# A change to a kernel

A Trainium2 kernel in raw Bass. Each change is traced through the code before it is run; then its result is given, and at the end why.

## The inputs

The reference program's inputs, by name, type and shape:

~~~text
x: float32 [16, 512, 640]
ctx_2048: float32 [16, 512, 1024]
L0_xattn_to_q_w: float32 [640, 640]
L0_xattn_to_k_w: float32 [1024, 640]
L0_xattn_to_v_w: float32 [1024, 640]
L0_xattn_to_k_object_w: float32 [1024, 640]
L0_xattn_to_v_object_w: float32 [1024, 640]
L0_xattn_to_k_others_w: float32 [1024, 640]
L0_xattn_to_v_others_w: float32 [1024, 640]
L0_xattn_to_k_ip_w: float32 [1024, 640]
L0_xattn_to_v_ip_w: float32 [1024, 640]
L0_xattn_to_out_w: float32 [640, 640]
L0_xattn_to_out_b: float32 [640]
~~~

## The kernel

This version passes the check below. Parts that the changes do not touch are left out, as marked.

~~~python
import math
from collections import namedtuple
from contextlib import ExitStack
import concourse.bass as bass
from concourse import mybir
ALU = mybir.AluOpType
ACT = mybir.ActivationFunctionType
AX_X = mybir.AxisListType.X
F32 = mybir.dt.float32
F32R = mybir.dt.float32r
BATCH = 16
TOK = 512
# ... lines 13 to 16 left out
QC = CH // P
CC = CTX // P
HPU = P // HD
# ... lines 20 to 24 left out
HI, LO = 0, 1
PASSES = ((HI, HI), (HI, LO), (LO, HI))
# ... lines 27 to 30 left out
TXT_ROWS = ((0, 384), (384, 768), (768, 1024), (1024, 1232))
TXT = len(TXT_BATCHES)
V_TXT = (2, 3, 0, 1)
RUNS = TXT + BATCH
S_COLS = CH // 2
N_SM = BATCH * N_OBJ
SM = N_OBJ + N_OTH
KR = 5
K_COLS = SM + IPN
CH2, CC2 = CH // 2, CC // 2
OPS = 7
A11, A12, S4, A22, S1, S2, S3 = range(OPS)
B11, B21, B22, T4, T1, T2, T3 = range(OPS)
PRODUCT_ORDER = (0, 5, 6, 4, 1, 3, 2)
OP_PARTS = ((B11, B22), (B22, T4), (T4, OPS))
V_TILES = 3
TILE_PAIRS = V_TILES + BATCH // 2 * V_TILES
def v_tiles(n):
# ... lines 49 to 58 stand in the diff
PAIRS = HPU * QT // 2
ITEMS = HPU * KT
DUOS = ITEMS // 2
ROWS_S = 3 * HD
TURN = 2 * GROUPS * HPU
ROWS_ST = ROWS_S + 2 * GROUPS
BLOCKS = ((HI, HI), (LO, HI), (HI, LO))
IP = GROUPS - 1
# ... lines 67 to 81 stand in the diff
Y_LATE = {k: (2 * k, min(2 * k + 2, PRODUCTS)) for k in range(STEPS)}
Attention = namedtuple("Attention", "sync_ops pool_ops pe_ops act_ops dve_ops wq wq_raw xs x_raw s_ps st_ps om_ps "
                                    "from_second_packs from_values")
Projections = namedtuple("Projections", "sync scalar vector gpsimd tensor")
SyncOps = namedtuple("SyncOps", "load_rows pack_keys pack_queries first_values first_lse rest")
PoolOps = namedtuple("PoolOps", "copy_rows less_max rest")
PeOps = namedtuple("PeOps", "queries scores rest")
ActOps = namedtuple("ActOps", "rows rest")
DveOps = namedtuple("DveOps", "set_rows keep_queries rows rest")
def attention(nc, d):
    def sem(name):
        return nc.alloc_semaphore(name)
    def at(name, shape, dt, offset):
        return nc.alloc_sbuf_tensor_at(name, shape, dt, offset=offset)
    def size(shape):
        return 4 * math.prod(shape[1:])
    def below(name, shape, dt):
        nonlocal top
        top -= size(shape)
        return at(name, shape, dt, top)
    def above(name, shape, dt):
        nonlocal low
        low += size(shape)
        return at(name, shape, dt, low - size(shape))
    pack, values_shape = [P, HPU, TOK], [P, KT, P]
    top, low = nc.sbuf_usable_end // P * P, -(-nc.sbuf_base // P) * P
    x_raw = at("xs_raw", [P, QC, TOK], F32, top - QC * TOK * 4)
    xs = below("xs", [P, 2, QC, TOK], F32R)
    wq_raw = at("wq_raw", [P, QC, CH], F32, top - QC * CH * 4)
    wq = below("wq", [P, 2, QC, CH], F32R)
    negmax = below("negmax", [P, VR, GROUPS, HPU, QT], F32)
    sums = below("sums", [P, VR, GROUPS, HPU, QT], F32)
    logs = below("logs", [P, GROUPS, HPU, QT], F32)
    neglse = below("neglse", [P, GROUPS, HPU, QT], F32)
    neglse2 = below("neglse2", [P, QT, 2, GROUPS, HPU], F32R)
    lse_t = below("lse_t", [P, P], F32R)
    q_out = below("q_out", [P, 2, TOK], F32R)
    small = below("small", [P, HPU * QT, SMALL], F32)
    q_first, k_first = below("qpack0", pack, F32R), below("kpack0", pack, F32R)
    q_second, k_second = below("qpack1", pack, F32R), below("kpack1", pack, F32R)
# ... lines 122 to 130 stand in the diff
    probs = above("probs", [P, PR, TOK], F32)
    heads = above("heads", [P, HR, 2, TOK], F32R)
    out = above("out", [P, OR, TOK], F32)
    bias = above("bias", [P, QC], F32)
    s_ps = nc.alloc_psum_tensor("s_ps", [P, 2, 2, 512], F32)
    st_ps = nc.alloc_psum_tensor("st_ps", [P, 2, 512], F32)
    om_ps = nc.alloc_psum_tensor("om_ps", [P, 2, 512], F32)
    o_ps, m_ps = om_ps[:, 0, :], om_ps[:, 1, :]
    const_in = sem("const_in")
    wo_in = [sem(f"wo_in{c}") for c in range(QC)]
    x_in = [sem(f"x_in{c}") for c in range(QC)]
    w_hi, w_lo = sem("w_hi"), sem("w_lo")
    x_hi, x_lo = sem("x_hi"), sem("x_lo")
    x_read = sem("x_read")
    rows_in, rows_set = sem("rows_in"), sem("rows_set")
    q_acc, q_hi, q_lo = sem("q_acc"), sem("q_hi"), sem("q_lo")
    q_packed = [sem(f"q_packed{r}") for r in range(QKR)]
    k_packed = [sem(f"k_packed{r}") for r in range(QKR)]
    v_in = [sem(f"v_in{r}") for r in range(VR)]
    s_done = sem("s_done")
    s_max = sem("s_max")
    s_exp = sem("s_exp")
    row_max = sem("row_max")
    sm_sub = sem("sm_sub")
    sm_exp = sem("sm_exp")
    sm_sum = sem("sm_sum")
    ln_done = sem("ln_done")
    lse_step = sem("lse_step")
    lse_turned = sem("lse_turned")
    lse_packed = [sem(f"lse_packed{r}") for r in range(QKR)]
    st_done = sem("st_done")
    p_done = sem("p_done")
    pv_done = sem("pv_done")
    o_hi, o_lo = sem("o_hi"), sem("o_lo")
    y_done = sem("y_done")
    y_added = sem("y_added")
    res_in = [sem(f"res_in{r}") for r in range(OR)]
    res_last = [sem(f"res_last{c}") for c in range(QC)]
    y_last = sem("y_last")
    y_out = [sem(f"y_out{r}") for r in range(OR)]
    def unit(u):
# ... lines 172 to 181 stand in the diff
        return m_ps if w in (LAST - 1, UNITS - 1) or w < LAST else s_ps[:, 1 - (w - LAST) // 2, (w - LAST) % 2, :]
    def output_rows(w):
        return out[:, w % OR, :] if w < LAST else x_raw[:, w - LAST, :]
    def small_groups(h):
        s = small[:, QT * PARTS[h][0]:QT * PARTS[h][1], :]
        return s[:, :, 0:N_TXT], s[:, :, N_TXT:SMALL].rearrange("p w (g n) -> p w g n", g=2)
    def small_stats(tile, u, h):
        s = tile[:, u % VR, :, PARTS[h][0]:PARTS[h][1], :].rearrange("p g j t -> p (j t) g")
        return s[:, :, 0], s[:, :, 1:IP]
    def over_keys(stats, n):
        dims = len(stats.shape)
        return stats.unsqueeze(dims).to_broadcast([*stats.shape, n])
    small_rows = small[ROWS_S:ROWS_ST, :, :].rearrange("p w n -> p (w n)")[:, 0:TOK]
    def sync_ops(sp):
        def block_rows(u):
            return u // QC, slice(u % QC * P, (u % QC + 1) * P)
        def load_x(m, chunks):
            for c in chunks:
                if c < QC - 1:
                    sp.wait_ge(x_read, (m // QC - 1) * (QC - 1) + c + 1)
                else:
                    sp.wait_ge(q_acc, m)
                sp.dma_start(x_raw[:, c, :], d["xT"][m // QC, c * P:(c + 1) * P, :]).then_inc(x_in[c], 16)
        def pack_keys(u):
            r, (b, cols) = u % QKR, block_rows(u)
            if u >= QKR:
                sp.wait_ge(st_done, DUOS * (u - QKR + 1))
            for n, (_, part) in enumerate(BLOCKS):
                sp.dma_start(kpack[r][n * HD:(n + 1) * HD, :, :].bitcast(F32),
                             d["kT"][b, part, cols, :].rearrange("(j c) t -> c j t", c=HD)).then_inc(k_packed[r], 16)
        def pack_queries(u):
            r = u % QKR
            if u >= QKR:
                sp.wait_ge(st_done, DUOS * (u - QKR + 1))
            sp.wait_ge(q_lo, u + 1)
            for n, (part, _) in enumerate(BLOCKS):
                sp.dma_start(qpack[r][n * HD:(n + 1) * HD, :, :].bitcast(F32), q_out[:, part, :].bitcast(F32)).then_inc(q_packed[r], 16)
        def pack_lse(u):
            sp.wait_ge(lse_turned, u + 1)
            for b in range(QT):
                rows = qpack[u % QKR][ROWS_S:ROWS_ST, :, :].bitcast(F32).rearrange("c j (t b i) -> c j t b i", t=QT, b=QT)
                sp.dma_start(rows[:, :, :, b, :], lse_t[b * TURN:(b + 1) * TURN, :].bitcast(F32)
                             .rearrange("c (t i) -> c t i", t=QT)).then_inc(lse_packed[u % QKR], 16)
        def load_values(u):
            r, (b, cols) = u % VR, block_rows(u)
            if u >= VR:
                sp.wait_ge(pv_done, KT * (u - VR + 1))
            row = 0
            for g, n in (("txt", N_TXT), ("obj", N_OBJ), ("oth", N_OTH), ("rest", REST)):
                sp.dma_start(vt[r][row:row + n, 0, :], d[f"v_{g}_rows"][b * n:(b + 1) * n, cols]).then_inc(v_in[r], 16)
                row += n
            sp.dma_start(vt[r][:, 1:KT, :], d["v_ip_rows"][b, :, cols].rearrange("(t p) n -> p t n", p=P))\
                .then_inc(v_in[r], 16)
        def load_residual(w):
            b, rows = block_rows(w)
            if w >= OR:
                sp.wait_ge(y_out[w % OR], 16 * (use(w, OR) - 1))
            sp.dma_start(out[:, w % OR, :], d["xT"][b, rows, :]).then_inc(res_in[w % OR], 16)
        def store_output(w):
            b, rows = block_rows(w)
            sp.wait_ge(y_added, w + 1)
            sp.dma_start(d["yT"][b, rows, :], output_rows(w)).then_inc(y_out[w % OR] if w < LAST else y_last, 16)
        def load_last_residuals():
            sp.wait_ge(q_acc, UNITS)
            for w in range(LAST, UNITS):
                b, rows = block_rows(w)
                sp.dma_start(output_rows(w), d["xT"][b, rows, :]).then_inc(res_last[w - LAST], 16)
        def first_values():
            load_values(0)
            load_values(1)
        def first_lse():
# ... lines 253 to 283 stand in the diff
            for r in range(OR):
                sp.wait_ge(y_out[r], 16 * len(range(r, LAST, OR)))
            sp.wait_ge(y_last, 16 * QC)
        return SyncOps(load_rows, pack_keys, pack_queries, first_values, first_lse, rest)
    def pool_ops(pool):
        def copy_rows(r):
            pool.wait_ge(rows_set, r)
            pool.wait_ge(sm_sub, 4 if r < FIRST - 1 else 4 * (FIRST - 2))
            nc.gpsimd.tensor_copy(kpack[r][ROWS_S:ROWS_ST, :, :],
                                  kpack[0][ROWS_S:ROWS_ST, :, :].bitcast(F32)).then_inc(rows_set, 1)
            pool.wait_ge(rows_set, r + 1)
        def split_wo(c):
            pool.wait_ge(wo_in[c], 16)
            nc.gpsimd.tensor_copy(wo[:, HI, c, :], wo_raw[:, c, :]).then_inc(w_hi, 1)
            pool.wait_ge(w_hi, c + 1)
            nc.gpsimd.tensor_tensor(wo[:, LO, c, :], wo_raw[:, c, :], wo[:, HI, c, :].bitcast(F32),
                                    ALU.subtract).then_inc(w_lo, 1)
        def split_x(m, c):
            pool.wait_ge(x_in[c], 16 * (m // QC))
            nc.gpsimd.tensor_copy(xs[:, HI, c, :], x_raw[:, c, :]).then_inc(x_hi, 1)
            pool.wait_ge(x_hi, m - QC + c + 1)
            nc.gpsimd.tensor_tensor(xs[:, LO, c, :], x_raw[:, c, :], xs[:, HI, c, :].bitcast(F32),
                                    ALU.subtract).then_inc(x_lo, 1)
        def less_max(u, h):
            txt, two = small_groups(h)
            m_txt, m_two = small_stats(negmax, u, h)
# ... lines 310 to 328 stand in the diff
            j, t0, n, r = p // 2, 2 * (p % 2), PAIRS * u + p, u % QKR
            if p == 0:
                pe.wait_ge(q_packed[r], 16 * len(BLOCKS) * use(u, QKR))
# ... lines 332 to 337 stand in the diff
                                        kpack[r][0:ROWS_S, j, :], start=True, stop=True)
            last.then_inc(s_done, 1)
        def scores_t(u, duo):
            r, n = u % QKR, DUOS * u + duo
            if duo == 0:
                pe.wait_ge(lse_packed[r], 16 * QT * use(u, QKR))
                if u < QKR:
                    pe.wait_ge(rows_set, u + 1)
            if u >= LATE and duo > 0:
                pe.wait_ge(p_done, n - 1)
            elif n > 0:
                pe.wait_ge(p_done, n)
            if u == LATE and duo == 1:
                pe.wait_ge(s_exp, PAIRS * UNITS)
            for z in range(2):
                kt, j = (2 * duo + z) // HPU, (2 * duo + z) % HPU
                last = nc.tensor.matmul(transposed(u, duo)[:, z, :], kpack[r][0:ROWS_ST, j, kt * P:(kt + 1) * P],
                                        qpack[r][0:ROWS_ST, j, :], start=True, stop=True)
            last.then_inc(st_done, 1)
        def values(u, kt):
            r = u % VR
            if kt == 0:
                pe.wait_ge(v_in[r], 16 * 5 * use(u, VR))
                if u > 0:
                    pe.wait_ge(o_lo, u)
            pe.wait_ge(p_done, DUOS * u + HPU // 2 * (kt + 1))
            for j in range(HPU):
                last = nc.tensor.matmul(o_ps[j * HD:(j + 1) * HD, :], vt[r][:, kt, j * HD:(j + 1) * HD],
                                        probs[:, (ITEMS * u + HPU * kt + j) % PR, :], start=(kt == 0), stop=(kt == KT - 1))
            last.then_inc(pv_done, 1)
        def queries(u, products):
            if products[0] == 0:
                if unit(u - Y_LAG):
                    pe.wait_ge(y_added, u - Y_LAG + 1)
                elif u > 0:
                    pe.wait_ge(q_lo, u)
            cols = slice(u % QC * P, (u % QC + 1) * P)
            for n in products:
                c, (pw, px) = n // len(PASSES), PASSES[n % len(PASSES)]
                if u > 0 and u % QC == 0 and n % len(PASSES) == 0:
                    pe.wait_ge(x_lo, u - QC + c + 1)
                last = nc.tensor.matmul(m_ps[:, :], wq[:, pw, c, cols], xs[:, px, c, :], start=(n == 0),
                                        stop=(n == PRODUCTS - 1))
                if u % QC == QC - 1 and n % len(PASSES) == len(PASSES) - 1 and c < QC - 1:
                    last.then_inc(x_read, 1)
            if products[-1] == PRODUCTS - 1:
                last.then_inc(q_acc, 1)
        def output(w, products):
# ... lines 386 to 392 stand in the diff
                    pe.wait_ge(y_added, w)
# ... lines 394 to 399 stand in the diff
                last.then_inc(y_done, 1)
        def output_upto_last(w):
            pe.wait_ge(o_lo, UNITS - 1)
            if w in (LAST + 2, LAST + 3):
                pe.wait_ge(p_done, DUOS * UNITS)
            if w == UNITS - 1:
                pe.wait_ge(y_added, LAST)
            for n in range(PRODUCTS - len(PASSES)):
                z, (pw, po) = n // len(PASSES), PASSES[n % len(PASSES)]
                nc.tensor.matmul(product_bank(w), wo[:, pw, z, (w - LAST) * P:(w - LAST + 1) * P],
                                 heads[:, (LAST + z) % HR, po, :], start=(n == 0), stop=False)
        def output_last(w):
            pe.wait_ge(o_lo, UNITS)
            for n, (pw, po) in enumerate(PASSES):
# ... lines 414 to 460 stand in the diff
                output_last(w)
        return PeOps(queries, scores, rest)
    def act_ops(act):
        def prob(u, duo):
            x = 2 * duo
            act.wait_ge(st_done, DUOS * u + duo + 1)
            kt_done = KT * u + (x + 1 - PR) // HPU + 1
            if kt_done > 0:
                act.wait_ge(pv_done, kt_done)
            at = (ITEMS * u + x) % PR
# ... lines 471 to 477 stand in the diff
                                            bias=negmax[:, r, IP, j, t:t + 1],
                                            accum_out=sums[:, r, IP, j, t:t + 1])
            last.then_inc(s_exp, 1)
        def small_exp(u, h):
            act.wait_ge(sm_sub, 4 * u + 2 * (h + 1))
            part = small[:, QT * PARTS[h][0]:QT * PARTS[h][1], :]
            nc.scalar.activation(part, part, ACT.Exp).then_inc(sm_exp, 1)
        def logs_of(u):
            act.wait_ge(sm_sum, 4 * u + 4)
            act.wait_ge(s_exp, PAIRS * (u + 1))
# ... lines 488 to 515 stand in the diff
            nc.vector.tensor_copy(kpack[0][ROWS_S:ROWS_ST, :, :],
                                  small_rows.unsqueeze(1).to_broadcast([2 * GROUPS, HPU, TOK])).then_inc(rows_set, 1)
        def pair_max(u, p):
            j, t0, n, r = p // 2, 2 * (p % 2), PAIRS * u + p, u % VR
            dve.wait_ge(s_done, n + 1)
            nc.vector.tensor_reduce(negmax[:, r, IP, j, t0:t0 + 2], s_ps[:, n % 2, :, SMALL:TOK], AX_X, ALU.max,
                                    negate=True).then_inc(s_max, 1)
            for h, (first, _) in enumerate(PARTS):
                if p == 2 * first and u > 0:
                    dve.wait_ge(sm_sum, 4 * (u - 1) + 2 + 2 * h)
            if n == 0:
                dve.wait_ge(rows_set, 1)
            w = j * QT + t0
            nc.vector.tensor_copy(small[:, w:w + 2, :], s_ps[:, n % 2, :, 0:SMALL]).then_inc(s_max, 1)
        def small_max(u, h):
            txt, two = small_groups(h)
            m_txt, m_two = small_stats(negmax, u, h)
            dve.wait_ge(s_max, 2 * PAIRS * u + 2 * PAIRS_UPTO[h])
            nc.vector.tensor_reduce(m_txt, txt, AX_X, ALU.max, negate=True).then_inc(row_max, 1)
            nc.vector.tensor_reduce(m_two, two, AX_X, ALU.max, negate=True).then_inc(row_max, 1)
        def small_sums(u, h):
            txt, two = small_groups(h)
            s_txt, s_two = small_stats(sums, u, h)
            dve.wait_ge(sm_exp, 2 * u + h + 1)
            nc.vector.tensor_reduce(s_txt, txt, AX_X, ALU.add).then_inc(sm_sum, 1)
            nc.vector.tensor_reduce(s_two, two, AX_X, ALU.add).then_inc(sm_sum, 1)
        def neg_lse(u):
            hi, lo = (neglse2[:, :, part, :, :].rearrange("p t g j -> p g j t") for part in (HI, LO))
            dve.wait_ge(ln_done, u + 1)
            nc.vector.tensor_tensor(neglse[:, :, :, :], negmax[:, u % VR, :, :, :], logs[:, :, :, :],
                                    ALU.subtract).then_inc(lse_step, 1)
            dve.wait_ge(lse_step, 3 * u + 1)
            nc.vector.tensor_copy(hi, neglse[:, :, :, :]).then_inc(lse_step, 1)
            dve.wait_ge(lse_step, 3 * u + 2)
            nc.vector.tensor_tensor(lo, neglse[:, :, :, :], hi.bitcast(F32), ALU.subtract).then_inc(lse_step, 1)
        def turn_lse(u):
            dve.wait_ge(lse_step, 3 * u + 3)
            if u > 0:
                dve.wait_ge(lse_packed[(u - 1) % QKR], 16 * QT * use(u - 1, QKR))
            nc.vector.transpose(lse_t[:, :].bitcast(F32).rearrange("c (t i) -> c t i", t=QT), neglse2[:, :, :, :, :].bitcast(F32).rearrange("p t a g j -> p t (a g j)")).then_inc(lse_turned, 1)
        def keep_queries(u):
            dve.wait_ge(q_acc, u + 1)
            if u > 0:
                dve.wait_ge(q_packed[(u - 1) % QKR], 16 * len(BLOCKS) * use(u - 1, QKR))
            nc.vector.tensor_scalar(q_out[:, HI, :], m_ps[:, :], SCALE, None, ALU.mult).then_inc(q_hi, 1)
            dve.wait_ge(q_hi, u + 1)
            nc.vector.scalar_tensor_tensor(out=q_out[:, LO, :], in0=m_ps[:, :], scalar=SCALE,
                                           in1=q_out[:, HI, :].bitcast(F32), op0=ALU.mult,
                                           op1=ALU.subtract).then_inc(q_lo, 1)
        def heads_hi(u):
            dve.wait_ge(pv_done, KT * (u + 1))
            if u >= HR:
                dve.wait_ge(y_done, (u - HR) // QC * QC + QC)
            nc.vector.tensor_copy(heads[:, u % HR, HI, :], o_ps[:, :]).then_inc(o_hi, 1)
        def heads_lo(u):
            dve.wait_ge(o_hi, u + 1)
            nc.vector.tensor_tensor(heads[:, u % HR, LO, :], o_ps[:, :], heads[:, u % HR, HI, :].bitcast(F32),
                                    ALU.subtract).then_inc(o_lo, 1)
        def add_output(w):
            if w == 0:
                dve.wait_ge(const_in, 16)
            dve.wait_ge(y_done, w + 1)
            if w < LAST:
                dve.wait_ge(res_in[w % OR], 16 * use(w, OR))
            else:
                dve.wait_ge(res_last[w - LAST], 16)
# ... lines 582 to 605 stand in the diff
                neg_lse(m - 3)
# ... lines 607 to 621 stand in the diff
    att = d["attention"] = attention(nc, d)
    wq, wq_raw, xs, x_raw = att.wq, att.wq_raw, att.xs, att.x_raw
    v_ps, k_ps, t_ps = att.s_ps, att.st_ps, att.om_ps
    def sem(name):
        return nc.alloc_semaphore(name)
    def at(name, shape, dt, offset):
        return nc.alloc_sbuf_tensor_at(name, shape, dt, offset=offset)
    def size(*shape):
        return 4 * math.prod(shape)
    def both(name, shape, offset):
        return at(name, shape, F32R, offset), at(f"{name}_raw", shape, F32, offset)
    base, end = -(-nc.sbuf_base // P) * P, nc.sbuf_usable_end // P * P
    w_size, c_size, ops_size = size(2, CC, CH), size(2, CC, IPN), size(2, OPS, CC2, P)
    in_w2 = base
    in_c0 = in_w2 + w_size
    in_k_out = in_c0 + c_size
    in_k_small = in_k_out + -(-size(KR, 2, K_COLS) // P) * P
    in_c1 = in_k_small + size(2, QC, 2 * N_SM)
# ... lines 640 to 749 left out
    for run in range(TXT):
        ORDER += [("k", run, m) for m in range(QC)]
        ORDER += {1: [("s", 0, 0)], 2: [("s", 1, 0)], 3: [("t", 0, 0)]}.get(run, [])
# ... lines 753 to 756 left out
    for run in range(TXT, RUNS):
        ORDER += [("k", run, m) for m in range(QC)]
        ORDER += {TXT + 1: [("s", 2, 0)], TXT + 2: [("s", 3, 0)]}.get(run, [])
# ... lines 760 to 789 left out
    NUMBER = {piece: n for n, piece in enumerate(piece for step in ORDER for piece in SPLITS.get(step, ()))}
# ... lines 791 to 802 left out
    def first_step(n):
        return (n + PAIRS + STEPS - 2) // STEPS, (n + PAIRS + STEPS - 2) % STEPS
# ... lines 805 to 810 left out
    def sync_part(sp):
# ... lines 812 to 902 left out
        first.pack_keys(0)
        first.pack_keys(1)
        for n in range(CC):
            load_c(K_LOAD[RUNS - 1], n)
        first.pack_queries(0)
        first.pack_queries(1)
        sp.wait_ge(k_acc, k_base(RUNS - 1))
        first.first_values()
        first.pack_keys(2)
        first.pack_queries(2)
# ... lines 913 to 915 left out
    def scalar_part(act):
# ... lines 917 to 1044 left out
        for i, step in enumerate(ORDER):
            for piece in SPLITS.get(step, ()):
# ... lines 1047 to 1054 left out
    def vector_part(dve):
# ... lines 1056 to 1132 left out
        for step in ORDER:
# ... lines 1134 to 1139 left out
            for piece in SPLITS.get(step, ()):
                split_lo(*piece)
            if step == ("k", RUNS - 2, 0):
                first.set_rows()
                first.keep_queries(0)
            if step == ("k", RUNS - 2, 2):
                first.keep_queries(1)
# ... lines 1147 to 1152 left out
            if step == ("k", RUNS - 1, 0):
                first.keep_queries(2)
# ... lines 1155 to 1157 left out
    def gpsimd_part(pool):
# ... lines 1159 to 1165 left out
        for run in range(TXT, RUNS):
            for m in range(QC):
# ... lines 1168 to 1172 left out
                if (run, m) in FIRST_LESS:
                    first.less_max(*FIRST_LESS[(run, m)])
        pool.wait_ge(k_acc, k_base(RUNS))
        pool.wait_ge(k_fill, k_base(RUNS) - k_base(TXT))
    def tensor_part(pe):
        def k_first():
            for q in range(CC):
                pe.wait_ge(piece_lo, split_upto(("c", 0, q)))
                for m in range(QC):
                    for z, (pw, px) in enumerate(PASSES):
                        last = nc.tensor.matmul(k_place(0, m)[:, 0:k_width(0)], w0[:, pw, q, m * P:(m + 1) * P],
                                                c[0][:, px, q, 0:k_width(0)], start=(q == 0 and z == 0),
                                                stop=(q == CC - 1 and z == len(PASSES) - 1))
# ... lines 1186 to 1188 left out
        def first_scores(n):
# ... lines 1190 to 1192 left out
            first.scores(n // PAIRS, n % PAIRS)
        def k_block(run, m):
# ... lines 1195 to 1201 left out
            for q in range(CC):
                if m == 0:
                    pe.wait_ge(piece_lo, split_upto(("c", K_LOAD[run], q)))
                for z, (pw, px) in enumerate(PASSES):
                    last = nc.tensor.matmul(k_place(run, m)[:, 0:n], w[name][:, pw, q, m * P:(m + 1) * P],
                                            c[b][:, px, q, a:a + n], start=(q == 0 and z == 0),
                                            stop=(q == CC - 1 and z == len(PASSES) - 1))
# ... lines 1209 to 1212 left out
        def v_tile(run, t):
# ... lines 1214 to 1220 left out
            for half in range(2):
                for q in range(CC):
                    for z, (px, pw) in enumerate(PASSES):
                        last = nc.tensor.matmul(v_place(run, t, half)[0:rows, 0:CH2], c[b][:, px, q, a:a + rows],
                                                w2[:, pw, q, half * CH2:(half + 1) * CH2],
                                                start=(q == 0 and z == 0), stop=(q == CC - 1 and z == len(PASSES) - 1))
            last.then_inc(v_acc, 1)
        def product(g, n):
# ... lines 1229 to 1250 left out
            for q in range(CC2):
                for z, (px, pw) in enumerate(PASSES):
                    last = nc.tensor.matmul(pair_bank(g, i), ops[r][:, px, i, q, 0:rows], w_ops[:, pw, i, q, :],
                                            start=not adds and q == 0 and z == 0,
                                            stop=q == CC2 - 1 and z == len(PASSES) - 1, skip_group_check=adds)
# ... lines 1256 to 1277 left out
        for kind, a, b in ORDER:
# ... lines 1279 to 1281 left out
            elif kind == "k":
                if (a, b) == (RUNS - 2, 0):
                    pe.wait_ge(piece_lo, split_upto(("q", 0, QC - 1), ("x", 0, QC - 1)))
                    pe.wait_ge(s_sb, 4)
                    first.queries(0, range(PRODUCTS))
                if (a, b) == (RUNS - 2, 2):
                    first.queries(1, range(PRODUCTS))
                if (a, b) == (RUNS - 1, 1):
                    first.queries(2, range(PRODUCTS))
# ... lines 1291 to 1299 left out
        first.queries(FIRST - 1, range(PRODUCTS))
        pe.wait_ge(k_lo, k_base(RUNS))
    d["projections"] = Projections(sync_part, scalar_part, vector_part, gpsimd_part, tensor_part)
def attend(nc, d):
    projections, att = d["projections"], d["attention"]
    with ExitStack() as ctx:
        block = ctx.enter_context(nc.Block())
        @block.sync
        def _(sp):
            projections.sync(sp)
            att.sync_ops(sp).rest()
        @block.gpsimd
        def _(pool):
            projections.gpsimd(pool)
            att.pool_ops(pool).rest()
        @block.tensor
        def _(pe):
            projections.tensor(pe)
            att.pe_ops(pe).rest()
        @block.scalar
        def _(act):
            projections.scalar(act)
            att.act_ops(act).rest()
        @block.vector
        def _(dve):
            projections.vector(dve)
            att.dve_ops(dve).rest()
# ... lines 1327 to 1332 left out
def kernel(**inputs):
# ... lines 1334 to 1341 left out
    for g, n in (("txt", N_TXT), ("obj", N_OBJ), ("oth", N_OTH), ("rest", REST)):
# ... lines 1343 to 1349 left out
    rows = _np.zeros((2 * GROUPS, TOK), _np.float32)
# ... lines 1351 to 1360 left out
    for g, n in (("txt", N_TXT), ("obj", N_OBJ), ("oth", N_OTH), ("rest", REST)):
# ... lines 1362 to 1367 left out
~~~

## The check

Each version is built for the chip and then run in the instruction-level simulator with its race detector on. The run must end, and the outputs must be finite and agree with the reference within bounds. A version can fail by a data race, a semaphore race, a deadlock, NaN or inf, wrong values, a read of memory that it has not written, or a refusal by the build. The simulator fills memory that was never written with NaN and refuses most reads of bytes that still belong to an earlier tile. The race detector takes semaphore waits and drains, with what follows from them, as order. Queue order serves between TensorE's matmuls and transposes, except in the row-tile case below; on another engine it does not order a compute instruction's write after an earlier compute instruction's read, whatever the distance. It also counts as data races, when nothing orders them, two engines on one PSUM bank and 32-partition quadrant, reads included; two matmuls from different row tiles of one tiling mode into one bank and quadrant; and two Pool instructions in which different Q7 cores both read or both write the same 16 partitions, the cores being counted from each operand's start partition. A wait on an engine's compute instruction covers its earlier compute instructions. Most reads of SBUF or PSUM bytes last written under another tensor's name are refused, padding included.

## Change 1, to the kernel above

~~~diff
--- before.py
+++ after.py
@@ -49,10 +49,10 @@
     return [(a, min(P, n - a)) for a in range(0, n, P)]
 UNITS = BATCH * QC
 QKR = 4
-VR = 3
+VR = 2
 OR = 2
 HR = 9
-PR = 6
+PR = 8
 STEPS = 8
 QT = TOK // P
 KT = TOK // P
@@ -67,15 +67,15 @@
 PARTS = ((0, HPU // 2), (HPU // 2, HPU))
 PAIRS_UPTO = [2 * to for _, to in PARTS]
 PRODUCTS = QC * len(PASSES)
-Q_AHEAD = {5: (4, 8), 7: (11, 13)}
-Q_BEHIND = {4: (0, 4), 5: (8, 11), 7: (13, 15)}
-Q_AHEAD_FIRST = {3: (4, 7), 5: (10, 12), 7: (13, 15)}
-Q_BEHIND_FIRST = {1: (0, 4), 3: (7, 10), 5: (12, 13)}
-X_STEPS = {0: (0,), 1: (1,), 2: (2,), 3: (3,), 4: (4,)}
+Q_AHEAD = {5: (1, 6), 6: (6, 9), 7: (11, 13)}
+Q_BEHIND = {4: (0, 1), 6: (9, 11), 7: (13, 15)}
+Q_AHEAD_FIRST = {2: (0, 3), 3: (3, 7), 5: (8, 10), 6: (10, 12), 7: (12, 15)}
+Q_BEHIND_FIRST = {4: (7, 8)}
 X_EARLY = 3
 Y_LAG = 9
-Y_AHEAD = {1: (0, 5), 3: (10, 15)}
-Y_BEHIND = {1: (5, 10)}
+Y_SLOT = 5
+Y_AHEAD = {1: (0, 4), 2: (5, 8), 3: (10, 15)}
+Y_BEHIND = {1: (4, 5), 2: (8, 10)}
 FIRST = 4
 LAST = UNITS - QC
 LATE = UNITS - 2
@@ -122,9 +122,8 @@
     from_second_packs = top
     qpack = [q_first, q_second] + [below(f"qpack{r}", pack, F32R) for r in range(2, QKR)]
     k_early = [k_first, k_second] + [below(f"kpack{r}", pack, F32R) for r in range(2, QKR - 1)]
-    v_early = [below(f"vt{r}", values_shape, F32) for r in range(VR - 1)]
+    vt = [below(f"vt{r}", values_shape, F32) for r in range(VR)]
     from_values = top
-    vt = v_early + [above(f"vt{VR - 1}", values_shape, F32)]
     kpack = k_early + [above(f"kpack{QKR - 1}", pack, F32R)]
     wo_raw = at("wo_raw", [P, QC, CH], F32, low + QC * CH * 4)
     wo = above("wo", [P, 2, QC, CH], F32R)
@@ -172,10 +171,10 @@
         return 0 <= u < UNITS
     def use(u, ring):
         return u // ring + 1
-    def pair_at(m, k):
+    def first_pair(m, k):
         return (m - 1, k - 6) if k >= 6 else (m - 2, k + 2)
-    def duo_at(m, k):
-        return (m - 3, k - 6) if k >= 6 else (m - 4, k + 2)
+    def pair_at(w, k):
+        return (w + 2 + (k + 3) // PAIRS, (k + 3) % PAIRS)
     def transposed(u, duo):
         return s_ps[:, 0, :, :] if u >= LATE and duo % 2 else st_ps[:, :, :]
     def product_bank(w):
@@ -253,31 +252,31 @@
             pack_lse(0)
         def load_rows():
             sp.dma_start(small_rows, d["group_rows"]).then_inc(rows_in, 16)
-        def slot(m):
-            if unit(m - Y_LAG) and m - Y_LAG < LAST:
-                load_residual(m - Y_LAG)
-            if m == UNITS:
+        def slot(w):
+            if unit(w - Y_SLOT) and w - Y_SLOT < LAST:
+                load_residual(w - Y_SLOT)
+            if w == UNITS - FIRST:
                 load_last_residuals()
-            if unit(m - 1) and m > FIRST:
-                pack_queries(m - 1)
-            if unit(m - 3):
-                pack_lse(m - 3)
-            if unit(m - 2):
-                load_values(m - 2)
-            if unit(m - Y_LAG):
-                store_output(m - Y_LAG)
-            if (m + 1) % QC == 0 and unit(m + 1):
-                load_x(m + 1, range(X_EARLY))
-            if unit(m):
-                pack_keys(m)
-            if (m + 1) % QC == 0 and unit(m + 1):
-                load_x(m + 1, range(X_EARLY, QC))
+            if w > 0 and unit(w + 3):
+                pack_queries(w + 3)
+            if w > 0 and unit(w + 1):
+                load_values(w + 1)
+            if unit(w + 1):
+                pack_lse(w + 1)
+            if unit(w - Y_SLOT):
+                store_output(w - Y_SLOT)
+            if w % QC == 0 and unit(w + 5):
+                load_x(w + 5, range(X_EARLY))
+            if unit(w + 4):
+                pack_keys(w + 4)
+            if w % QC == 0 and unit(w + 5):
+                load_x(w + 5, range(X_EARLY, QC))
         def rest():
             pack_queries(FIRST - 1)
             pack_keys(FIRST - 1)
-            for m in range(FIRST, UNITS + Y_LAG):
-                slot(m)
-                if m == FIRST + 1:
+            for w in range(UNITS + Y_SLOT):
+                slot(w)
+                if w == 1:
                     sp.dma_start(bias[:, :], d["bias"]).then_inc(const_in, 16)
                     for c in range(QC):
                         sp.dma_start(wo_raw[:, c, :], d["wo"][c * P:(c + 1) * P, :]).then_inc(wo_in[c], 16)
@@ -310,19 +309,26 @@
             pool.wait_ge(row_max, 4 * u + 2 * (h + 1))
             nc.gpsimd.tensor_tensor(txt, txt, over_keys(m_txt, N_TXT), ALU.add).then_inc(sm_sub, 1)
             nc.gpsimd.tensor_tensor(two, two, over_keys(m_two, N_OBJ), ALU.add).then_inc(sm_sub, 1)
-        def slot(m):
-            for k in range(STEPS):
-                if k in (3, 6) and unit(m - 2):
-                    less_max(m - 2, k // 6)
-                if m % QC == 0 and unit(m):
-                    for c in X_STEPS.get(k, ()):
-                        split_x(m, c)
-                if m == FIRST + 3 and k < QC:
-                    split_wo(k)
+        def slot(w):
+            m = w + 4
+            x_due = m % QC == 0 and unit(m)
+            if x_due:
+                for c in range(2):
+                    split_x(m, c)
+            if unit(w + 2):
+                less_max(w + 2, 0)
+            if x_due:
+                for c in range(2, QC):
+                    split_x(m, c)
+            if w in (3, 4):
+                for c in ((0, 1, 2), (3, 4))[w - 3]:
+                    split_wo(c)
+            if unit(w + 2):
+                less_max(w + 2, 1)
         def rest():
             copy_rows(FIRST - 1)
-            for m in range(FIRST, UNITS + Y_LAG):
-                slot(m)
+            for w in range(UNITS):
+                slot(w)
         return PoolOps(copy_rows, less_max, rest)
     def pe_ops(pe):
         def scores(u, p):
@@ -332,6 +338,7 @@
                 pe.wait_ge(k_packed[r], 16 * len(BLOCKS) * use(u, QKR))
             if n >= 2:
                 pe.wait_ge(s_exp, n - 1)
+                pe.wait_ge(s_max, 2 * (n - 1))
             for z in range(2):
                 t = t0 + z
                 last = nc.tensor.matmul(s_ps[:, n % 2, z, :], qpack[r][0:ROWS_S, j, t * P:(t + 1) * P],
@@ -386,7 +393,6 @@
             if products[0] == 0:
                 if w == 0:
                     pe.wait_ge(w_lo, QC)
-                pe.wait_ge(o_lo, w // QC * QC + QC)
                 if unit(w + Y_LAG - 1):
                     pe.wait_ge(q_lo, w + Y_LAG)
                 elif w > 0:
@@ -394,6 +400,8 @@
             cols = slice(w % QC * P, (w % QC + 1) * P)
             for n in products:
                 z, (pw, po) = n // len(PASSES), PASSES[n % len(PASSES)]
+                if n % len(PASSES) == 0:
+                    pe.wait_ge(o_lo, w // QC * QC + z + 1)
                 last = nc.tensor.matmul(m_ps[:, :], wo[:, pw, z, cols], heads[:, (w // QC * QC + z) % HR, po, :],
                                         start=(n == 0), stop=(n == PRODUCTS - 1))
             if products[-1] == PRODUCTS - 1:
@@ -414,47 +422,45 @@
                 last = nc.tensor.matmul(product_bank(w), wo[:, pw, QC - 1, (w - LAST) * P:(w - LAST + 1) * P],
                                         heads[:, (UNITS - 1) % HR, po, :], start=False, stop=(n == len(PASSES) - 1))
             last.then_inc(y_done, 1)
-        def products_at(m, k, q_at, y_at):
-            if k in q_at and unit(m):
-                queries(m, range(*q_at[k]))
-            if k in y_at and unit(m - Y_LAG):
-                output(m - Y_LAG, range(*y_at[k]))
-        def slot(m):
-            alone = m < Y_LAG and m % QC > 0
+        def products_at(w, k, q_at, y_at):
+            if k in y_at and unit(w - Y_SLOT):
+                output(w - Y_SLOT, range(*y_at[k]))
+            if k in q_at and unit(w + 4):
+                queries(w + 4, range(*q_at[k]))
+        def slot(w):
+            alone = w < Y_SLOT and (w + 4) % QC > 0
             for k in range(STEPS):
-                u, duo = duo_at(m, k)
-                if unit(u):
-                    scores_t(u, duo)
-                if k in (0, 2, 4) and unit(m - 4):
-                    values(m - 4, k // 2)
-                products_at(m, k, Q_AHEAD_FIRST if alone else Q_AHEAD, Y_AHEAD)
-                u, p = pair_at(m, k + 1) if k + 1 < STEPS else pair_at(m + 1, 0)
+                scores_t(w, k)
+                if k == 0 and w > 0:
+                    values(w - 1, 2)
+                    values(w - 1, 3)
+                if k == 4:
+                    values(w, 0)
+                    values(w, 1)
+                products_at(w, k, Q_AHEAD_FIRST if alone else Q_AHEAD, Y_AHEAD)
+                u, p = pair_at(w, k + 1)
                 if unit(u):
                     scores(u, p)
-                products_at(m, k, Q_BEHIND_FIRST if alone else Q_BEHIND, Y_BEHIND)
-                if k == 6 and unit(m - 4):
-                    values(m - 4, k // 2)
-        def late_slot(m):
+                products_at(w, k, Q_BEHIND_FIRST if alone else Q_BEHIND, Y_BEHIND)
+        def late_slot(w):
             for k in range(STEPS):
-                u, duo = duo_at(m, k)
-                if unit(u):
-                    scores_t(u, duo)
-                if k == STEPS - 2 and m - 4 == UNITS - 1:
-                    output(m - Y_LAG, range(*Y_LATE[k]))
-                    output(m - Y_LAG, range(*Y_LATE[k + 1]))
-                    output_upto_last(LAST)
-                if k % 2 == 0:
-                    values(m - 4, k // 2)
-                if k < STEPS - 2 or m - 4 < UNITS - 1:
-                    output(m - Y_LAG, range(*Y_LATE[k]))
+                scores_t(w, k)
+                if k == 0:
+                    if w == LATE:
+                        values(w - 1, 2)
+                    values(w - 1, 3)
+                if k in (2, 4, 6):
+                    values(w, k // 2 - 1)
+                output(w - Y_SLOT, range(*Y_LATE[k]))
         def rest():
-            scores_t(0, 0)
-            scores_t(0, 1)
-            scores(FIRST - 2, 2)
-            for m in range(FIRST, LATE + 4):
-                slot(m)
-            for m in range(LATE + 4, UNITS + 4):
-                late_slot(m)
+            scores(2, 2)
+            scores(2, 3)
+            for w in range(LATE):
+                slot(w)
+            for w in range(LATE, UNITS):
+                late_slot(w)
+            output_upto_last(LAST)
+            values(UNITS - 1, 3)
             for w in range(LAST + 1, UNITS):
                 output_upto_last(w)
             for w in range(LAST, UNITS):
@@ -471,7 +477,7 @@
             nc.scalar.activation(probs[:, at:at + 2, :], transposed(u, duo), ACT.Exp).then_inc(p_done, 1)
         def ip_sums(u, p):
             j, t0, n, r = p // 2, 2 * (p % 2), PAIRS * u + p, u % VR
-            act.wait_ge(s_max, 2 * (n + 1))
+            act.wait_ge(s_max, 2 * n + 1)
             for z in range(2):
                 t = t0 + z
                 last = nc.scalar.activation(s_ps[:, n % 2, z, SMALL:TOK], s_ps[:, n % 2, z, SMALL:TOK], ACT.Exp,
@@ -488,28 +494,34 @@
             if u > 0:
                 act.wait_ge(lse_step, 3 * u)
             nc.scalar.activation(logs[:, :, :, :], sums[:, u % VR, :, :, :], ACT.Ln).then_inc(ln_done, 1)
-        def slot(m):
-            for k in range(STEPS):
-                u, duo = duo_at(m, k)
-                if unit(u):
-                    prob(u, duo)
-                rows(m, k)
-        def rows(m, k):
+        def first_rows(m, k):
             if k == 1 and unit(m - 3):
                 logs_of(m - 3)
-            u, p = pair_at(m, k)
+            u, p = first_pair(m, k)
             if unit(u):
                 ip_sums(u, p)
             if k == 0 and unit(m - 3):
                 small_exp(m - 3, 1)
             if k == 3 and unit(m - 2):
                 small_exp(m - 2, 0)
+        def slot(w):
+            for k in range(STEPS):
+                prob(w, k)
+                if k == 3 and unit(w + 1):
+                    logs_of(w + 1)
+                if k == 7 and unit(w + 2):
+                    small_exp(w + 2, 1)
+                u, p = pair_at(w, k)
+                if unit(u):
+                    ip_sums(u, p)
+                if k == 3 and unit(w + 2):
+                    small_exp(w + 2, 0)
         def rest():
-            prob(0, 0)
-            prob(0, 1)
-            for m in range(FIRST, UNITS + Y_LAG):
-                slot(m)
-        return ActOps(rows, rest)
+            small_exp(1, 1)
+            ip_sums(2, 2)
+            for w in range(UNITS):
+                slot(w)
+        return ActOps(first_rows, rest)
     def dve_ops(dve):
         def set_rows():
             dve.wait_ge(rows_in, 16)
@@ -582,24 +594,37 @@
             nc.vector.scalar_tensor_tensor(out=output_rows(w), in0=product_bank(w),
                                            scalar=bias[:, w % QC:w % QC + 1], in1=output_rows(w),
                                            op0=ALU.add, op1=ALU.add).then_inc(y_added, 1)
-        def slot(m):
+        def slot(w):
             for k in range(STEPS):
-                if k == 0 and unit(m - 5):
-                    heads_hi(m - 5)
-                    heads_lo(m - 5)
-                row_work(m, k)
-                if k == 3 and m < LATE + 4 and unit(m - Y_LAG):
-                    add_output(m - Y_LAG)
-                if k == 0 and m > LATE + 4 and unit(m - Y_LAG - 1):
-                    add_output(m - Y_LAG - 1)
-                if k == 4 and unit(m - 2):
-                    small_sums(m - 2, 0)
-        def row_work(m, k):
-            u, p = pair_at(m, k)
+                u, p = pair_at(w, k)
+                if unit(u):
+                    pair_max(u, p)
+                if k == 0:
+                    if unit(w + 1):
+                        small_sums(w + 1, 1)
+                    if w > 0 and unit(w + 3):
+                        keep_queries(w + 3)
+                    if w > LATE and unit(w - Y_SLOT - 1):
+                        add_output(w - Y_SLOT - 1)
+                if k == 1 and unit(w + 2):
+                    small_max(w + 2, 0)
+                if k == 2 and unit(w - 1):
+                    heads_hi(w - 1)
+                    heads_lo(w - 1)
+                if k == 3:
+                    if w < LATE and unit(w - Y_SLOT):
+                        add_output(w - Y_SLOT)
+                    if unit(w + 1):
+                        neg_lse(w + 1)
+                        turn_lse(w + 1)
+                if k == 4 and unit(w + 2):
+                    small_sums(w + 2, 0)
+                if k == 5 and unit(w + 2):
+                    small_max(w + 2, 1)
+        def first_rows(m, k):
+            u, p = first_pair(m, k)
             if unit(u):
                 pair_max(u, p)
-            if k == 0 and unit(m - 1) and m > FIRST:
-                keep_queries(m - 1)
             if k == 1 and unit(m - 3):
                 small_sums(m - 3, 1)
             if k == 2 and unit(m - 3):
@@ -607,15 +632,14 @@
                 turn_lse(m - 3)
             if k in (2, 5) and unit(m - 2):
                 small_max(m - 2, k // 5)
-        def rows(m, k):
-            row_work(m, k)
             if k == 4 and unit(m - 2):
                 small_sums(m - 2, 0)
         def rest():
             keep_queries(FIRST - 1)
-            for m in range(FIRST, UNITS + Y_LAG + 1):
-                slot(m)
-        return DveOps(set_rows, keep_queries, rows, rest)
+            pair_max(2, 2)
+            for w in range(UNITS + Y_SLOT + 1):
+                slot(w)
+        return DveOps(set_rows, keep_queries, first_rows, rest)
     return Attention(sync_ops, pool_ops, pe_ops, act_ops, dve_ops, wq, wq_raw, xs, x_raw, s_ps, st_ps, om_ps,
                      from_second_packs, from_values)
 def project_context(nc, d):
~~~

### Trace

1. Hunks in order.
- Constants: `VR` 3→2 (`vt`, `negmax`, `sums`, `v_in`), `PR` 6→8 (`probs`).
- New `Q_*` and `Y_*` product tables; `X_STEPS` removed; `Y_SLOT = 5` added.
- Both `vt` tiles come from `below`; `vt2` leaves the `above` region.
- The old `pair_at` is renamed `first_pair`; a new `pair_at(w, k)` is added; `duo_at` is removed.
- Sync `slot` is re-indexed by w = m − 4, with `load_values` moved before `pack_lse`.
- Pool `slot`: `split_x`, `less_max` and `split_wo` are reordered.
- `scores` gains `pe.wait_ge(s_max, 2 * (n - 1))`, for `s_ps`.
- `output`: the `o_lo` wait becomes one per chunk z.
- PE `slot`, `late_slot` and `rest` are reordered.
- `ip_sums`: the wait on `s_max` drops from `2 * (n + 1)` to `2 * n + 1`.
- ACT and DVE `slot` and `rest` are reordered; `first_rows` takes over the early path.

2. Sizes. `PRODUCTS = 15` follows from the tables, so QC = 5 and UNITS = 80. QT = KT = 4. `PAIRS_UPTO`, the eight steps and `PAIRS = HPU * QT // 2` give HPU = 4 and PAIRS = DUOS = 8. `s_ps` has shape `[P, 2, 2, 512]` in F32. Each `[n % 2, z]` slice is 512 × 4 = 2048 bytes per partition, which is one whole bank. Pair n therefore owns two banks, one per z, on all 128 partitions.

3. Accesses to the banks of pair n.
- PE writes both banks in `scores`, then increments `s_done`.
- DVE `pair_max` waits `s_done >= n + 1`, then issues `tensor_reduce(negmax..., s_ps[:, n % 2, :, SMALL:TOK], ...).then_inc(s_max, 1)`. This brings `s_max` to 2n + 1.
- DVE then issues `tensor_copy(small[:, w:w + 2, :], s_ps[:, n % 2, :, 0:SMALL]).then_inc(s_max, 1)`. This brings `s_max` to 2n + 2.
- ACT `ip_sums` reads and writes `s_ps[:, n % 2, z, SMALL:TOK]` for z = 0 and 1.

4. Does the new wait in `ip_sums` still keep ACT and DVE apart on those banks? The old value `2 * (n + 1)` is reached only when the copy completes. The new value `2 * n + 1` is reached when the reduce completes. That covers the `negmax` bias and the write over the columns that the reduce read. It does not cover the copy. For n = 0, ACT waits `s_max >= 1`, and the copy yields 2. For n = 18 (`ip_sums(2, 2)` in `rest`), ACT waits for 37 and the copy yields 38. For n = 639, ACT waits for 1279 and the copy yields 1280.

5. Could another wait order the two instructions? On the DVE side, the waits between reduce and copy are `sm_sum`, a DVE semaphore, and `rows_set` at n = 0. Neither follows from `s_exp` of pair n. On the ACT side, take `ip_sums(2, 2)` in `rest`. It follows `small_exp(1, 1)`, which waits `sm_sub >= 8`. That value comes from Pool `less_max(1, 1)`, which depends on `row_max` of unit 1 and so on `s_max >= 32` only. In slot 0 at k = 0, `prob(0, 0)` waits `st_done >= 1`, and `ip_sums(2, 3)` (n = 19) follows with `s_max >= 39`. PE issued `scores(2, 3)` before `scores_t(0, 0)`, with the new wait `s_max >= 36`, which is the copy of pair 17. Nothing known to ACT reaches 40. The copy and the Exp of these pairs are unordered.

6. Is the overlap harmless because the columns differ? The copy takes `0:SMALL` and the Exp takes `SMALL:TOK` of the same 2 KiB bank on partitions 0 to 127. The Trainium skill, "PSUM — Partial Sum Buffer", states that ScalarE and VectorE on one bank and quadrant collide even at disjoint columns, and that guarding must go by bank and quadrant, not by address. The check counts exactly this case as a data race. The fault is in the body of `ip_sums`, so the lowered wait applies to every pair. The early path reaches `ip_sums` through `first.rows`, whose call sites are left out, but pairs 18 and 19 stand in the printed `rest` and `slot`.

7. The added wait in `scores`. `s_max >= 2 * (n - 1)` is the copy of pair n − 2, the previous user of the same banks. It restores the PE write-after-read order that used to pass through `s_exp`. It places no order between ACT and DVE within pair n.

8. Can a build refusal come first? `probs` grows by 2 × 2048 = 4096 bytes in the `above` region, and `vt2` (4 × 128 × 4 = 2048 bytes) leaves it, a net gain of 2048 bytes. `vt` stays at two tiles in the `below` region, and `negmax` and `sums` shrink. The total cannot be formed from the printed lines. No new operand type or engine appears. The Q tables cover products 0 to 14 once, in order: (0,1), (1,6), (6,9), (9,11), (11,13), (13,15). The first-slot tables give (0,3), (3,7), (7,8), (8,10), (10,12), (12,15). The Y tables give (0,4), (4,5), (5,8), (8,10), (10,15).

9. Handover from the early path. `first_step` and its callers are partly left out. The old `rest` began with `scores(2, 2)`, and old ACT slot 4 began at pair (2, 2), so pairs 0 to 17 run early. The new `rest` issues (2, 2) on PE, ACT and DVE. `pair_at(0, 0)` is (2, 3), which PE also pre-issues, and PE at step k issues `pair_at(w, k + 1)`. At k = 7 that is `(w + 3, 2)`, and k = 0 of the next slot gives `(w + 3, 3)`. On PE the call is `pair_at(w, 8)` = (w + 2 + 11 // 8, 11 % 8) = (w + 3, 3), which corrects the previous sentence: ACT and DVE at k = 7 handle (w + 3, 2), and PE runs one pair ahead. The sequence has no gap.

10. `VR = 2` on `negmax` and `sums`. In DVE slot w, pairs of unit w + 3 begin at k = 5 and overwrite the slot of unit w + 1. `neg_lse(w + 1)` runs at k = 3 and waits `lse_step` on its own read. ACT `logs_of(w + 1)` at k = 3 precedes `ip_sums(w + 3, 0)` at k = 5. These risks arise later than pair 18 in any case. `load_values(w + 1)` waits `pv_done >= 4w`, which PE meets at k = 0 of slot w with `values(w - 1, 3)`.

11. `PR = 8`. `prob(0, 4)` has x = 8 and needs `pv_done >= 1 // 4 + 1 = 1`. PE issues `scores_t(0, 4)`, then `values(0, 0)`, whose `p_done` wait is only for 2. For w = 1 to 78, `prob(w, 0)` needs `4w − 1`, met by `values(w - 1, 2)` at k = 0, whose `p_done` wait of 8w − 2 is already satisfied. No cycle forms here.

12. Weighing. The bank conflict of steps 4 to 6 is structural: every pair has a DVE copy and an ACT read-write on the same banks, and the wait in `ip_sums` does not cover the copy. It is met at the first `ip_sums`, before the reordered steady-state slots can expose a deadlock or a ring fault. No refusal by the build follows from the printed lines. The forecast is a data race on `s_ps` between the `tensor_copy` in `pair_max` and the Exp in `ip_sums`.

Verdict before the run: it fails with a data race (chance of passing: 3 in 100).

### Result

The version failed with a data race.

~~~text
PsumBankConflict: PSUM bank conflict (core 0): Activation READ(s_ps) and the earlier DVE READ(s_ps) both use PSUM bank 0, partitions 0-31, and nothing orders them: the earlier instruction is DVE instruction #638 and engine Activation is only synchronized with DVE instructions through #637.
Prior Instruction I-26295 : DVE TensorCopy wait:S[rows_set]>=1 out=[dt.float32@small_60_set:[[1360, 128], [1, 170]]] in=[dt.float32@s_ps_set:[[2048, 128], [512, 2], [1, 85]]]  update:S[s_max]++1
Current Instruction I-20287 : ACT Activation wait:S[s_max]>=1 out=[dt.float32@s_ps_set+85:[[2048, 128], [1, 427]], dt.float32@sums_54_set+48:[[128, 128], [1, 1]]] in=[dt.float32@s_ps_set+85:[[2048, 128], [1, 427]], dt.float32@negmax_53_set+48:[[128, 128], [1, 1]], 1, 0] func=ActivationFunctionType.Exp 
~~~

## Trying a fix

Steps 4 to 6 found this fault. DVE #638 is the `tensor_copy` of pair 0 in `pair_max`; the Activation is the Exp of `ip_sums`, whose `s_max` wait for 1 covers only reduce #637. A repair can make it wait for 2.

~~~diff
--- before.py
+++ after.py
@@ -478,5 +478,5 @@
         def ip_sums(u, p):
             j, t0, n, r = p // 2, 2 * (p % 2), PAIRS * u + p, u % VR
-            act.wait_ge(s_max, 2 * n + 1)
+            act.wait_ge(s_max, 2 * (n + 1))
             for z in range(2):
                 t = t0 + z
~~~

The Exp of every pair now follows its copy, so `s_exp` again stands for both readers, also where late units reuse `s_ps`. The copies at p = 0 and 4 wait for `sm_sum` from steps 4 and 0, fed by `small_exp` at ACT steps 3 and 7, earlier than the matching `ip_sums`; no cycle appears. The remaining risk is a second fault in the reordered slots, the two-slot rings or the left-out early path, including space. Chance of passing: 80 in 100.

The patched version passed the check.

The pass confirms the cause, and the check found no later fault; the patched version was not run on a chip. The patch cures the fault. It gives up the overlap of a pair's copy with its Exp, the one line of the change taken back. With it, `pe.wait_ge(s_max, 2 * (n - 1))` in `scores` adds no order, since `s_exp >= n - 1` now implies that copy; the line could go.

## Why change 1 failed

The deciding rule stands in the check and in the Trainium skill, "PSUM — Partial Sum Buffer": two engines on one bank and quadrant collide even at disjoint columns, reads included. Before the change, `act.wait_ge(s_max, 2 * (n + 1))` kept the Exp behind both DVE reads.

A chip would be harmed when the two overlap (not run): that page reports status 1004 and mostly wrong data for colliding readers; a write that collided only with a read landed intact.

The trace in hindsight. Step 4 decided it: its first example, n = 0, is the case reported. The result settles step 6's open point that the early path, whose call sites are left out, reaches `ip_sums` at pair 0, and step 8's unformed space total: the build accepted it. Step 9 first said that after `(w + 3, 2)` at k = 7 PE goes on with (w + 3, 3) in the next slot; PE issues (w + 3, 3) at k = 7 itself, as corrected in place. Step 9 also said that the old `rest` began with `scores(2, 2)`; on PE it began with `scores_t(0, 0)` and `scores_t(0, 1)`, and `scores(2, 2)` was only its first call of `scores`. Step 10 put the risks of `VR = 2` on `negmax` and `sums` later than pair 18; unit 2 already takes over the slot of unit 0 from pair 16, in the early path, where `first_rows` has `neg_lse(0)` at m = 3, k = 2, ahead of that pair at k = 6. The failing run stopped before the slots of steps 9 to 11 could be judged. The patched version ran them to the end, and its pass agrees with their finding of no gap, ring fault or cycle.

To carry over. When a cross-engine wait is lowered on a semaphore that the producer increments more than once per item, list which instruction each count stands for and check whether a skipped one touches the same PSUM bank and quadrant, or conflicts on the same bytes. Disjoint columns of one bank and quadrant do not make ScalarE and VectorE safe together.
